# A change to a kernel

A Trainium2 kernel in Tile for eight cores. Each change is traced through the code before it is run; then its result is given, and at the end why.

## The inputs

From the reference program:

~~~python
kernel_name = 'mk_seq_preln_d1_jaxref_r8_4b14d4'
_drawn_inputs = setup_float32
def setup_float32(seed: int=0):
    np.random.seed(seed)
    _w = jnp.asarray
    def _L0_attn_setup():
        import jax, jax.numpy as jnp
        import numpy as np
        HEADS = 16
        def _fm(t):
            return jax.nn.elu(t) + 1.0
        key = jax.random.key(0)
        ks = jax.random.split(key, 9)
        B, N, D = (4, 1024, 128)
        s = 1.0 / np.sqrt(D)
        return {'x': jax.random.normal(ks[0], (B, N, D), dtype=jnp.float32), 'wq': jax.random.normal(ks[1], (D, D), dtype=jnp.float32) * s, 'bq': jnp.zeros((D,), dtype=jnp.float32), 'wk': jax.random.normal(ks[2], (D, D), dtype=jnp.float32) * s, 'bk': jnp.zeros((D,), dtype=jnp.float32), 'wv': jax.random.normal(ks[3], (D, D), dtype=jnp.float32) * s, 'bv': jnp.zeros((D,), dtype=jnp.float32), 'wo': jax.random.normal(ks[4], (D, D), dtype=jnp.float32) * s, 'bo': jnp.zeros((D,), dtype=jnp.float32)}
    _L0_attn_in = _L0_attn_setup()
    def _L0_ffn_setup():
        import jax, jax.numpy as jnp
        import numpy as np
        B, S, D, E, F = (2, 256, 128, 8, 512)
        key = jax.random.key(0)
        ks = jax.random.split(key, 4)
        return {'hidden_states': jax.random.normal(ks[0], (B, S, D), dtype=jnp.float32), 'Wr': jax.random.normal(ks[1], (D, E), dtype=jnp.float32) * (1.0 / np.sqrt(D)), 'W1': jax.random.normal(ks[2], (E, D, F), dtype=jnp.float32) * (1.0 / np.sqrt(D)), 'b1': jnp.zeros((E, F), dtype=jnp.float32), 'W2': jax.random.normal(ks[3], (E, F, D), dtype=jnp.float32) * (1.0 / np.sqrt(F)), 'b2': jnp.zeros((E, D), dtype=jnp.float32)}
    _L0_ffn_in = _L0_ffn_setup()
    _d = {'L0_attn_x': _L0_attn_in['x'], 'L0_attn_wq': _L0_attn_in['wq'], 'L0_attn_bq': _L0_attn_in['bq'], 'L0_attn_wk': _L0_attn_in['wk'], 'L0_attn_bk': _L0_attn_in['bk'], 'L0_attn_wv': _L0_attn_in['wv'], 'L0_attn_bv': _L0_attn_in['bv'], 'L0_attn_wo': _L0_attn_in['wo'], 'L0_attn_bo': _L0_attn_in['bo'], 'L0_ffn_Wr': _L0_ffn_in['Wr'], 'L0_ffn_W1': _L0_ffn_in['W1'], 'L0_ffn_b1': _L0_ffn_in['b1'], 'L0_ffn_W2': _L0_ffn_in['W2'], 'L0_ffn_b2': _L0_ffn_in['b2']}
    _x0 = _d['L0_attn_x']
    _d['L0_attn_x'] = jax.random.normal(jax.random.fold_in(jax.random.key(0), 1), (4, 512, 128), dtype=_x0.dtype)
    del _x0
    return _d
def setup_float32(seed=0):
    import zlib
    import numpy as np
    out = dict(_drawn_inputs(seed))
    spreads = {'L0_attn_bq': (0.0, 2.0),
     'L0_attn_bk': (0.0, 2.0),
     'L0_attn_bv': (0.0, 0.1),
     'L0_attn_bo': (0.0, 0.1),
     'L0_ffn_b1': (0.0, 0.314),
     'L0_ffn_b2': (0.0, 0.1)}
    factors = {}
    for name, (base, spread) in spreads.items():
        noise = np.random.default_rng([zlib.crc32(name.encode()), seed]).standard_normal(out[name].shape)
        drawn = base * np.exp(spread * noise) if base else spread * noise
        out[name] = jnp.asarray(drawn.astype(out[name].dtype))
    for name, factor in factors.items():
        out[name] = (out[name] * factor).astype(out[name].dtype)
    return out
def setup_inputs():
    return {k: jnp.asarray(v).astype(jnp.bfloat16) for k, v in setup_float32(0).items()}
~~~

## The kernel

This version passes the check below.

~~~python
from concourse import bass, mybir
F32 = mybir.dt.float32
BF = mybir.dt.bfloat16
U32 = mybir.dt.uint32
ACT = mybir.ActivationFunctionType
ALU = mybir.AluOpType
def input_shard_spec():
    return {"L0_attn_x": (("core_a", "core_b"), None, None)}
def kernel(tc, ins, outs):
    nc = tc.nc
    out = outs[0]
    W = {k.replace("L0_attn_", "").replace("L0_ffn_", ""): v[tuple(slice(None) for _ in v.shape)] for k, v in ins.items()}
    V, S, T, G, Y = nc.vector, nc.scalar, nc.tensor, nc.gpsimd, nc.sync
    with tc.sbuf_pool(name="sb", bufs=1) as sb, tc.psum_pool(name="ps", bufs=1) as ps:
        def st(shape, dt=BF, name=None):
            return sb.tile(shape, dt, name=name, tag=name)
        def bank(b, shape, name, dt=F32):
            return ps.tile(shape, dt, name=name, tag=f"b{b}")
        xa = st([128, 4, 128], name="xa")
        xo = st([128, 2, 128], name="xo")
        wkv = st([128, 256], name="wkv")
        wq = st([128, 128], name="wq")
        wr = st([128, 8], name="wr")
        WOx = st([128, 264], name="WOx")
        bkv = st([2, 256], name="bkv")
        bq = st([2, 128], name="bq")
        bo = st([128, 1], name="bo")
        b1 = st([8, 512], name="b1")
        b2 = st([8, 128], name="b2")
        w1 = st([128, 8, 512], name="w1")
        w2 = st([128, 8, 512], name="w2")
        xv = W["x"][0].rearrange("(p j) d -> p j d", j=4)
        Y.dma_start(out=xa[:], in_=xv)
        S.preload_act_table_set("natural_log_exp_and_others")
        S.dma_start(out=wkv[:, 128:256], in_=W["wv"])
        Y.dma_start(out=wkv[:, 0:128], in_=W["wk"])
        hsp = Y.partition_id() % 2
        hpe = T.partition_id() % 2
        onesf = st([128, 512], name="onesf")
        V.memset(onesf[:], 1.0)
        V.memset(bkv[:, 0:128], 1.0)
        V.memset(bkv[:, 128:256], 0.0)
        V.memset(bq[:], 1.0)
        Y.dma_start(out=wq[:], in_=W["wq"])
        S.dma_start(out=bkv[0:1, 0:128], in_=W["bk"].unsqueeze(0))
        Y.dma_start(out=bkv[0:1, 128:256], in_=W["bv"].unsqueeze(0))
        S.dma_start(out=bq[0:1, :], in_=W["bq"].unsqueeze(0))
        Y.dma_start(out=xo[:], in_=xv[:, bass.ds(hsp * 2, 2), :])
        S.dma_start(out=WOx[:, 128:256], in_=W["wo"])
        Y.dma_start(out=wr[:], in_=W["Wr"])
        Y.dma_start(out=w1[:], in_=W["W1"].rearrange("e d f -> d e f"))
        Y.dma_start(out=w2[:], in_=W["W2"].rearrange("e (p c) d -> p e (c d)", c=4))
        epsc = st([128, 1], F32, name="epsc")
        epsz = st([128, 1], F32, name="epsz")
        neg1 = st([128, 1], F32, name="neg1")
        V.memset(epsc[:], 1e-5)
        V.memset(neg1[:], -1.0)
        V.memset(epsz[:], 1e-6)
        v1 = st([128, 4, 256], name="v1")
        CW = st([128, 272], name="CW")
        ident = CW[:, 128:256]
        G.affine_select(ident, onesf[:, 0:128], [[-1, 128]], ALU.is_equal, 0.0, base=0, channel_multiplier=1)
        bm = st([128, 128], name="bm")
        bmt = st([128, 128], name="bmt")
        G.affine_select(bmt[:].rearrange("p (a b) -> p a b", b=8), onesf[:, 0:128].rearrange("p (a b) -> p a b", b=8),
                        [[-8, 16], [0, 8]], ALU.is_ge, 0.0, base=0, channel_multiplier=1)
        G.affine_select(bm[:].rearrange("p (a b) -> p a b", b=8), bmt[:].rearrange("p (a b) -> p a b", b=8),
                        [[8, 16], [0, 8]], ALU.is_ge, 0.0, base=7, channel_multiplier=-1)
        io8 = st([128, 8], F32, name="io8")
        G.iota(io8[:], [[1, 8]], base=0, channel_multiplier=0, allow_small_or_imprecise_dtypes=True)
        G.memset(v1[:, :, 128:256], 1.0)
        G.dma_start(out=bo[:], in_=W["bo"].unsqueeze(1))
        G.dma_start(out=b1[:], in_=W["b1"])
        G.dma_start(out=b2[:], in_=W["b2"])
        stt = st([128, 4, 6], F32, name="stt")
        mv = st([128, 4, 2], F32, name="mv")
        lnv = st([128, 4], F32, name="lnv")
        rs = st([128, 4], F32, name="rs")
        xn = st([128, 4, 128], name="xn")
        xnT = st([128, 4, 128], name="xnT")
        for j in range(4):
            V.bn_stats(stt[:, j, :], xa[:, j, :])
            if j % 2:
                V.bn_aggr(mv[:, j - 1, :], stt[:, j - 1, :])
                V.bn_aggr(mv[:, j, :], stt[:, j, :])
                sl = slice(j - 1, j + 1)
                S.activation(lnv[:, sl], mv[:, sl, 1], ACT.Ln, bias=epsc[:], scale=1.0)
                S.activation(rs[:, sl], lnv[:, sl], ACT.Exp, scale=-0.5)
        pT = [bank(0, [128, 2, 128], "pT0", BF), bank(3, [128, 2, 128], "pT1", BF)]
        for j in range(4):
            V.tensor_scalar(xn[:, j, :], xa[:, j, :], mv[:, j, 0:1], rs[:, j:j + 1], ALU.subtract, ALU.mult)
            T.transpose(pT[j // 2][:, j % 2, :], xn[:, j, :], ident)
        S.copy(xnT[:, 0:2, :], pT[0][:])
        V.tensor_copy(xnT[:, 2:4, :], pT[1][:])
        pkv = [bank(1, [128, 2, 256], "pkv0"), bank(2, [128, 2, 256], "pkv1")]
        ek = st([128, 4, 128], name="ek")
        kf = st([128, 4, 128], name="kf")
        for hf in range(2):
            for i in range(2):
                j = 2 * hf + i
                T.matmul(pkv[hf][:, i, :], xnT[:, j, :], wkv[:], start=True, stop=False)
                T.matmul(pkv[hf][:, i, :], onesf[0:2, 0:128], bkv[:], start=False, stop=True)
        pq = bank(4, [128, 256], "pq")
        T.matmul(pq[:], wq[:], xnT[:, bass.ds(hpe * 2, 2), :].rearrange("p a b -> p (a b)"), start=True, stop=False)
        T.matmul(pq[:], bq[:], onesf[0:2, 0:256], start=False, stop=True)
        for hf in range(2):
            sl = slice(2 * hf, 2 * hf + 2)
            S.activation(ek[:, sl, :], pkv[hf][:, :, 0:128], ACT.Exp, bias=neg1[:], scale=1.0)
            V.tensor_copy(v1[:, sl, 0:128], pkv[hf][:, :, 128:256])
            V.scalar_tensor_tensor(kf[:, sl, :], ek[:, sl, :], 1.0, pkv[hf][:, :, 0:128], ALU.min, ALU.max)
        eq_ = st([128, 256], name="eq_")
        qT = st([128, 256], name="qT")
        S.activation(eq_[:], pq[:], ACT.Exp, bias=neg1[:], scale=1.0)
        V.scalar_tensor_tensor(qT[:], eq_[:], 1.0, pq[:], ALU.min, ALU.max)
        pk = bank(5, [128, 2, 128], "pk")
        for j in range(4):
            T.matmul(pk[:], kf[:, j, :], v1[:, j, :], start=(j == 0), stop=(j == 3))
        BD = st([128, 2, 128], name="BD")
        V.tensor_tensor(BD[:], pk[:], bm[:].unsqueeze(1).broadcast_to([128, 2, 128]), ALU.mult)
        V.tensor_scalar(CW[:, 0:128], ident, 1.0 / 128, None, ALU.subtract)
        pset = bank(6, [128, 512], "pset")
        T.matmul(pset[:, 0:8], CW[:, 0:128], wr[:], start=True, stop=True)
        V.tensor_copy(CW[:, 256:264], pset[:, 0:8])
        V.tensor_tensor(CW[:, 264:272], pset[:, 0:8], CW[:, 256:264], ALU.subtract)
        pwT = bank(7, [128, 3, 128], "pwT", BF)
        T.transpose(pwT[:, 0, :], WOx[:, 128:256], ident)
        for t in range(2):
            T.transpose(pwT[:, 1 + t, :], xo[:, t, :], ident)
        woT = st([128, 3, 128], name="woT")
        S.copy(woT[:], pwT[:])
        xoT = woT[:, 1:3, :].rearrange("p a b -> p (a b)")
        pset2 = bank(6, [128, 512], "pset2")
        T.matmul(pset2[:, 0:128], woT[:, 0, :], CW[:, 0:128], start=True, stop=True)
        T.matmul(pset2[:, 128:136], woT[:, 0, :], CW[:, 256:264], start=True, stop=False)
        T.matmul(pset2[:, 128:136], woT[:, 0, :], CW[:, 264:272], start=False, stop=True)
        T.matmul(pset2[0:1, 136:400], bo[:], CW[:, 0:264], start=True, stop=True)
        BO = st([1, 264], name="BO")
        S.copy(WOx[:, 0:128], pset2[:, 0:128])
        S.copy(WOx[:, 256:264], pset2[:, 128:136])
        S.copy(BO[:], pset2[0:1, 136:400])
        p2 = [bank((7, 1)[t], [128, 136], f"p2{t}") for t in range(2)]
        pxT = [bank((0, 2)[t], [128, 128], f"pxT{t}") for t in range(2)]
        for t in range(2):
            ts = slice(128 * t, 128 * t + 128)
            T.matmul(p2[t][:, 0:136], xoT[:, ts], CW[:, 128:264], start=True, stop=False, skip_group_check=True)
            T.matmul(p2[t][:, 128:136], xoT[:, ts], CW[:, 264:272], start=False, stop=False, skip_group_check=True)
            T.matmul(p2[t][:, 0:136], onesf[0:1, 0:128], BO[:, 128:264], start=False, stop=False, skip_group_check=True)
            T.matmul(pxT[t][:], CW[:, 0:128], xoT[:, ts], start=True, stop=False)
            T.matmul(pxT[t][:], BO[:, 0:128], onesf[0:1, 0:128], start=False, stop=False)
        lz = st([128, 2, 128], F32, name="lz")
        zz = st([128, 2, 128], F32, name="zz")
        sc = st([128, 2, 128], name="sc")
        l8 = st([128, 2, 8], F32, name="l8")
        ix = st([128, 2, 8], U32, name="ix")
        eqn = st([128, 2, 8], name="eqn")
        st2 = st([128, 2, 6], F32, name="st2")
        mv2 = st([128, 2, 2], F32, name="mv2")
        ln2 = st([128, 2], F32, name="ln2")
        rn2 = st([128, 2], F32, name="rn2")
        nb = st([128, 2], F32, name="nb")
        ej = st([128, 2, 8], F32, name="ej")
        es = st([128, 2], F32, name="es")
        pmx = st([128, 2], F32, name="pmx")
        dg = st([128, 2, 128], name="dg")
        xc = st([128, 2, 128], name="xc")
        x2s = st([128, 2, 128], F32, name="x2s")
        xm = st([128, 2, 8, 128], name="xm")
        eqT = st([8, 2, 128], name="eqT")
        wsl = st([128, 2, 8], F32, name="wsl")
        h = st([128, 2, 512], name="h")
        acc = st([128, 2, 128], F32, name="acc")
        y = st([128, 2, 128], name="y")
        pdn = []
        for t in range(2):
            ts = slice(128 * t, 128 * t + 128)
            pden = bank((3, 5)[t], [128, 128], f"pden{t}")
            pnum = bank((4, 6)[t], [128, 128], f"pnum{t}")
            T.matmul(pden[:], BD[:, 1, :], qT[:, ts], start=True, stop=True)
            T.matmul(pnum[:], BD[:, 0, :], qT[:, ts], start=True, stop=True)
            pdn.append((pden, pnum))
        for t in range(2):
            S.activation(lz[:, t, :], pdn[t][0][:], ACT.Ln, bias=epsz[:], scale=1.0)
            S.activation(zz[:, t, :], lz[:, t, :], ACT.Exp, scale=-1.0)
            V.tensor_tensor(sc[:, t, :], pdn[t][1][:], zz[:, t, :], ALU.mult)
            T.matmul(p2[t][:, 0:136], sc[:, t, :], WOx[:, 128:264], start=False, stop=True, skip_group_check=True)
            T.matmul(pxT[t][:], WOx[:, 0:128], sc[:, t, :], start=False, stop=True)
        for t in range(2):
            V.bn_stats(st2[:, t, :], p2[t][:, 0:128])
            V.max(l8[:, t, :], p2[t][:, 128:136])
            V.bn_aggr(mv2[:, t, :], st2[:, t, :])
            S.activation(ln2[:, t:t + 1], mv2[:, t, 1:2], ACT.Ln, bias=epsc[:], scale=1.0)
            S.activation(rn2[:, t:t + 1], ln2[:, t:t + 1], ACT.Exp, scale=-0.5)
            V.max_index(ix[:, t, :], l8[:, t, :], p2[t][:, 128:136])
            V.tensor_scalar(eqn[:, t, :], io8[:], ix[:, t, 0:1], None, ALU.is_equal)
            S.copy(xc[:, t, :], pxT[t][:])
            V.tensor_scalar(dg[:, t, :], ident, rn2[:, t:t + 1], None, ALU.mult)
            pe = bank((3, 5)[t], [8, 128], f"peT{t}", BF)
            for g in range(2):
                pm = bank((4, 6)[g], [128, 4, 128], f"pm{t}{g}")
                for i in range(4):
                    T.matmul(pm[:, i, :], eqn[:, t, 4 * g + i:4 * g + i + 1].broadcast_to([128, 128]), dg[:, t, :], start=True, stop=True)
                V.tensor_tensor(xm[:, t, 4 * g:4 * g + 4, :], pm[:], xc[:, t, :].unsqueeze(1).broadcast_to([128, 4, 128]), ALU.mult)
            T.transpose(pe[:], eqn[:, t, :], ident)
            V.tensor_copy(eqT[:, t, :], pe[:])
            V.scalar_tensor_tensor(nb[:, t:t + 1], l8[:, t, 0:1], -1.0, rn2[:, t:t + 1], ALU.mult, ALU.mult)
            S.activation(ej[:, t, :], l8[:, t, :], ACT.Exp, bias=nb[:, t:t + 1], scale=rn2[:, t:t + 1], accum_out=es[:, t:t + 1])
            S.copy(x2s[:, t, :], p2[t][:, 0:128])
            V.reciprocal(pmx[:, t:t + 1], es[:, t:t + 1])
            V.tensor_scalar(wsl[:, t, :], eqn[:, t, :], pmx[:, t:t + 1], None, ALU.mult)
        p1 = [bank((0, 2)[t], [128, 4, 128], f"p1{t}") for t in range(2)]
        for t in range(2):
            for e in range(8):
                for c in range(4):
                    T.matmul(p1[t][:, c, :], w1[:, e, c::4], xm[:, t, e, :], start=(e == 0 and c == 0), stop=False, skip_group_check=True)
            for c in range(4):
                T.matmul(p1[t][:, c, :], b1[:, c::4], eqT[:, t, :], start=False, stop=True, skip_group_check=True)
            S.activation(h[:, t, :], p1[t][:].rearrange("p c t -> p (c t)"), ACT.Gelu)
        for t in range(2):
            pb2 = bank((3, 5)[t], [128, 128], f"pb2{t}")
            T.matmul(pb2[:], eqT[:, t, :], b2[:], start=True, stop=True)
            V.scalar_tensor_tensor(acc[:, t, :], pb2[:], pmx[:, t:t + 1], x2s[:, t, :], ALU.mult, ALU.add)
        groups = [(0, 4), (4, 6), (6, 7), (7, 8)]
        for t in range(2):
            for gi, (a, b) in enumerate(groups):
                po = bank((4, 6, 7, 1)[gi], [128, b - a, 128], f"po{t}{gi}")
                for c in range(4):
                    T.matmul(po[:], h[:, t, 128 * c:128 * c + 128], w2[:, a:b, 128 * c:128 * c + 128], start=(c == 0), stop=(c == 3))
                for e in range(a, b):
                    dst = y[:, t, :] if e == 7 else acc[:, t, :]
                    V.scalar_tensor_tensor(dst, po[:, e - a, :], wsl[:, t, e:e + 1], acc[:, t, :], ALU.mult, ALU.add)
        every = [st([128, 8, 128], name=f"every{t}") for t in range(2)]
        with tc.collective(replica_groups=[list(range(8))], shared_outs=[every[0][:], every[1][:]], sems=2) as cc:
            for t in range(2):
                cc.remote_dma_broadcast_einops(every[t][:], y[:, t, :], remote_sem=cc.sems[t], repeat="R p f -> S p R f")
            for t in range(2):
                cc.wait_inc(cc.sems[t], 16, acquire=[every[t][:]])
        for t in range(2):
            for b in range(4):
                Y.dma_start(out=out[b].rearrange("(p h t) d -> p t h d", h=2, t=2)[:, t], in_=every[t][:, 2 * b:2 * b + 2, :])
~~~

## The check

Each version is built for the chip and then run in the instruction-level simulator with its race detector on. The run must end, and the outputs must be finite and agree with the reference within bounds. A version can fail by a data race, a semaphore race, a deadlock, NaN or inf, wrong values, a read of memory that it has not written, or a refusal by the build. The simulator fills memory that was never written with NaN and refuses most reads of bytes that still belong to an earlier tile. Tile gives a tile its slot at its first write; tiles of one tag take their slots in the order in which the code first writes them, while other ready work may be reordered; a deadlock over slots is found when the kernel is built.

## Change 1, to the kernel above

~~~diff
--- before.py
+++ after.py
@@ -1,4 +1,4 @@
-from concourse import bass, mybir
+from concourse import bass, libnrt, mybir
 F32 = mybir.dt.float32
 BF = mybir.dt.bfloat16
 U32 = mybir.dt.uint32
@@ -45,7 +45,7 @@
         S.dma_start(out=bkv[0:1, 0:128], in_=W["bk"].unsqueeze(0))
         Y.dma_start(out=bkv[0:1, 128:256], in_=W["bv"].unsqueeze(0))
         S.dma_start(out=bq[0:1, :], in_=W["bq"].unsqueeze(0))
-        Y.dma_start(out=xo[:], in_=xv[:, bass.ds(hsp * 2, 2), :])
+        Y.dma_start(out=xo[:], in_=xv[:, bass.ds(hsp, 2, step=2), :])
         S.dma_start(out=WOx[:, 128:256], in_=W["wo"])
         Y.dma_start(out=wr[:], in_=W["Wr"])
         Y.dma_start(out=w1[:], in_=W["W1"].rearrange("e d f -> d e f"))
@@ -101,7 +101,7 @@
                 T.matmul(pkv[hf][:, i, :], xnT[:, j, :], wkv[:], start=True, stop=False)
                 T.matmul(pkv[hf][:, i, :], onesf[0:2, 0:128], bkv[:], start=False, stop=True)
         pq = bank(4, [128, 256], "pq")
-        T.matmul(pq[:], wq[:], xnT[:, bass.ds(hpe * 2, 2), :].rearrange("p a b -> p (a b)"), start=True, stop=False)
+        T.matmul(pq[:].rearrange("p (a b) -> p a b", a=2), wq[:], xnT[:, bass.ds(hpe, 2, step=2), :], start=True, stop=False)
         T.matmul(pq[:], bq[:], onesf[0:2, 0:256], start=False, stop=True)
         for hf in range(2):
             sl = slice(2 * hf, 2 * hf + 2)
@@ -230,10 +230,16 @@
                     V.scalar_tensor_tensor(dst, po[:, e - a, :], wsl[:, t, e:e + 1], acc[:, t, :], ALU.mult, ALU.add)
         every = [st([128, 8, 128], name=f"every{t}") for t in range(2)]
         with tc.collective(replica_groups=[list(range(8))], shared_outs=[every[0][:], every[1][:]], sems=2) as cc:
+            for arm in tc.SwitchCoreId([mybir.EngineType.Pool]):
+                r = arm.logical % 8
+                root = libnrt.PhysicalAddress.from_phys(
+                    libnrt.logical_to_physical_core_id(arm.logical - r, arm.node_id_4), node_id=arm.node_id_4)
+                mask = libnrt.get_dma_mask_from_physical(arm.pa.phys, root.phys)
+                for t in range(2):
+                    cc.remote_dma(every[t][:, r, :], y[:, t, :], remote_sem=cc.sems[t], pid=root.pnc,
+                                  routing_id=root.rid, dma_engine_mask=mask)
             for t in range(2):
-                cc.remote_dma_broadcast_einops(every[t][:], y[:, t, :], remote_sem=cc.sems[t], repeat="R p f -> S p R f")
-            for t in range(2):
-                cc.wait_inc(cc.sems[t], 16, acquire=[every[t][:]])
-        for t in range(2):
-            for b in range(4):
-                Y.dma_start(out=out[b].rearrange("(p h t) d -> p t h d", h=2, t=2)[:, t], in_=every[t][:, 2 * b:2 * b + 2, :])
+                cc.wait_inc(cc.sems[t], 96, acquire=[every[t][:]])
+        for t in range(2):
+            Y.dma_start(out=out.rearrange("b (p t h) d -> t p b (h d)", h=2, t=2)[t],
+                        in_=every[t][:].rearrange("p (b h) d -> p b (h d)", h=2))
~~~

### Trace

1. Hunks in order.
   - The import gains `libnrt`.
   - The load of `xo` takes token columns `bass.ds(hsp, 2, step=2)` of `xv` instead of `bass.ds(hsp * 2, 2)`.
   - The `pq` matmul (tag b4, bank 4) reads `xnT[:, bass.ds(hpe, 2, step=2), :]` and writes `pq` through a three-dimensional view.
   - The broadcast becomes a `tc.SwitchCoreId` on Pool, with two `cc.remote_dma` calls per core into `every[t][:, r, :]` at `root`. The `cc.wait_inc` target goes from 16 to 96 on `cc.sems[0]` and `cc.sems[1]`.
   - Eight output DMAs become two, with a different token order.

2. `xo` load. `xv` is `"(p j) d -> p j d"` with j=4, so column j of partition p is token 4p+j. For hsp=0 the columns are 0 and 2; for hsp=1 they are 1 and 3. The largest index is 1+2=3, inside 4. The shape remains [128, 2, 128], and each run is still 128 contiguous bf16. Half t of a core with parity h now holds token 4p+2t+h. The bytes named stay inside the tensor; the closing line is `bass.ds(hsp, 2, step=2)` with `hsp = Y.partition_id() % 2`.

3. `pq` matmul. Do the queries use the same tokens as the residual? `xnT` column j is the transpose of `xn[:, j, :]`, which is token 4p+j. With hpe=0 the moving operand is [128, 2, 128] from j=0 and 2, and with hpe=1 from j=1 and 3. `hpe` and `hsp` are both `partition_id() % 2`, so the parity agrees.
   - The strided pair cannot be merged into one dimension, and the new line no longer merges it.
   - The output view is 2x128 over `pq[128, 256]`: 256 fp32, 1 KiB, one bank.
   - `start=True` clears the bits over bank 4 on all four quadrants and writes all 256 columns. The bias matmul then accumulates into the same 256 columns through the flat view.
   - Column 128t+p is token 4p+2t+h, as in `xoT`, whose slice `ts` is `128 * t` onward.
   
   Queries and residual match. Keys and values use all four columns in any order, so they are not altered.

4. Output map. `every[t]` is [128, 8, 128]; slot r holds sender r's `y[:, t, :]`. The old stores took slots `2 * b:2 * b + 2` for batch b, so r = 2b+h. The new view `"p (b h) d -> p b (h d)"` gives the same b and h.
   - On the DRAM side `"b (p t h) d -> t p b (h d)"` places token 4p+2t+h at (t, p, b, h), which is the token of step 2.
   - Grouping (h d) is legal because h steps 128 elements and d steps 1 over 128, so each run is 256 contiguous elements.
   - The shapes are [128, 4, 256] on both sides, with partitions in dim 0. For t=0 tokens 4p and 4p+1 are written, and for t=1 tokens 4p+2 and 4p+3. Together they cover 512 tokens per batch with no overlap.
   
   The permutation is consistent from load to store.

5. Destination of the remote DMAs. `r = arm.logical % 8`, and `root` is built from `arm.logical - r`.
   - Core 0: r=0, root 0, slot 0.
   - Core 3: r=3, root 0, slot 3.
   - Core 7: r=7, root 0, slot 7.
   
   All eight arms name logical core 0 of the group through `pid=root.pnc` and `routing_id=root.rid`. The slots are disjoint, 128 bf16 per partition each, so the eight senders do not collide on core 0. The source `y[:, t, :]` is fully written by the e==7 step of the last group before Tile lets the send read it. The sends are legal for their memory, since both ends are SBUF.

6. Increment count. Is 96 reachable at core 0? The old line waited for 16 with eight senders, which is 2 per sender for each t. That fits a broadcast that divides 16 DMA engines over 8 destinations. The Trainium skill (the DMA page) says each engine a DMA uses posts its own strongly ordered +1, and only the full count means that the data has landed. Now the per-sender count depends on `dma_engine_mask=mask`. 96 is an average of 12 engines over eight senders, for instance 4x16 + 4x8. The body of `get_dma_mask_from_physical` is not printed, so this sum cannot be formed for certain. If it is exactly 96, core 0 is released with all its slots landed. That part remains open.

7. The other cores. Which increments reach `cc.sems[t]` on core 3? The wait is `cc.wait_inc(cc.sems[t], 96, acquire=[every[t][:]])`. It stands after the `for arm` loop and under no core condition, so every core issues it for t=0 and t=1.
   - The only increments in the new text are `remote_sem=cc.sems[t]` of `cc.remote_dma`, and each accompanies a write aimed at `root`.
   - No arm ever has core 1 to 7 as root: for r=1..7, `arm.logical - r` is 0.
   - Values on core 3: start 0, after all eight senders finish 0, required 96. The same holds for both semaphores on cores 1, 2, 4, 5, 6 and 7.
   
   The removed line `remote_dma_broadcast_einops(... repeat="R p f -> S p R f")` was what gave each core its 16. Nothing printed replaces it away from the root.

8. Could a local increment on the sender meet the wait? A sender-side increment of `cc.sems[t]` is not written in the call. Even if each send raised the sender's own semaphore, one send per t uses at most 16 engines, which is 16 of 96. The non-root wait would still not be met.

9. What follows on a non-root core. The two output DMAs on `Y` read `every[t]` after the acquire, so they never start there. If the wait were somehow passed, slots of `every[t]` on those cores would have no writer at all, because only core 0 receives. The hang is met before that read.

10. Neighbours. On Pool the switch arms come after earlier setup work such as `G.dma_start(out=b2[:], ...)`, with no dependence back on the output stage. The PSUM tag order is unchanged, since no tile was added or moved. SBUF tiles keep their shapes, so space does not grow.

11. Weighing. The token permutation (steps 2 to 4) holds. The 96 at core 0 is plausible but not provable from the printed lines. The waits on cores 1 to 7 lack any increment on every schedule, and an incorrect 96 at the root would end the same way or release early. The certain fault is the unconditional wait for 96 on seven cores whose semaphores remain at 0. The forecast is a hang.

Verdict before the run: it deadlocks (chance of passing: 14 in 100).

### Result

The version deadlocked.

~~~text
concourse.bass_interp.DeadlockException: Deadlock detected!
 Core 4 deadlocked waiting for Sem101 (collective_0_88), sem=0 is_ge 96 in instruction I-3892
 Core 4 deadlocked waiting for Sem97 (barrier_Pool_Activation_PE_DVE_SP_release), sem=0 is_ge 1 in instruction I-2836
~~~

## Trying a fix

Step 7 found this: `sem=0 is_ge 96` on core 4 is the count `wait_inc` declares for a core no send targets. The `Y` output reads need it; the `Sem97` barrier wait likely follows. Every core stores `out`, so the send must again reach all eight, adding 16 each.

~~~diff
--- before.py
+++ after.py
@@ -231,14 +231,8 @@
         every = [st([128, 8, 128], name=f"every{t}") for t in range(2)]
         with tc.collective(replica_groups=[list(range(8))], shared_outs=[every[0][:], every[1][:]], sems=2) as cc:
-            for arm in tc.SwitchCoreId([mybir.EngineType.Pool]):
-                r = arm.logical % 8
-                root = libnrt.PhysicalAddress.from_phys(
-                    libnrt.logical_to_physical_core_id(arm.logical - r, arm.node_id_4), node_id=arm.node_id_4)
-                mask = libnrt.get_dma_mask_from_physical(arm.pa.phys, root.phys)
-                for t in range(2):
-                    cc.remote_dma(every[t][:, r, :], y[:, t, :], remote_sem=cc.sems[t], pid=root.pnc,
-                                  routing_id=root.rid, dma_engine_mask=mask)
             for t in range(2):
-                cc.wait_inc(cc.sems[t], 96, acquire=[every[t][:]])
+                cc.remote_dma_broadcast_einops(every[t][:], y[:, t, :], remote_sem=cc.sems[t], repeat="R p f -> S p R f")
+            for t in range(2):
+                cc.wait_inc(cc.sems[t], 16, acquire=[every[t][:]])
         for t in range(2):
             Y.dma_start(out=out.rearrange("b (p t h) d -> t p b (h d)", h=2, t=2)[t],
~~~

Each of eight senders adds 2 to every receiver's semaphore, so 16 is reached on all cores and all slots of `every[t]` are filled before the stores. The interleaved tokens of `xo` and `pq` and the two merged output DMAs stay. The remaining risk is a slip in that token order or in the merged view, which the hang hid; the index map 4p+2t+h agrees at load, matmul and store, so a pass is likely. Chance of passing: 91 in 100.

The patched version passed the check.

The run confirms that the broadcast with 16 ends the hang and that the token order and merged stores give right values; it was not run on a chip. The patch cures the fault but gives up the gather to `root`, leaving the `libnrt` import idle. "so the send must again reach all eight" is stronger than the hang alone requires: the count could be announced in the root's arm alone, since the join then pads the other arms up to it, with a local writer of `every[t]` elsewhere. Those cores would then not store the gathered result in `out`; whether the check would accept that is not printed, and no printed run tests it.

## Why change 1 failed

The rule that decides the case: a count announced with `cc.wait_inc` has to be reached on each core that announces it. By default the call executes nothing by itself; this core's later reads and writes of `every[t]` and the kernel's end wait for the count. That comes from the tools' settled behaviour. A chip would hang too: the Trainium skill's page on debugging hangs names unsatisfiable semaphore waits as a usual cause. Before the change each of eight senders added 2 on every core.

The trace in hindsight. The forecast was right. Step 7 decided it: all increments go to `root`, and the message shows the result for core 4. One wording there is loose: "every core issues it" holds for the announcement, but `cc.wait_inc` only declares the count; the later reads of `every[t]` and the kernel's end do the waiting.

Step 6 left the sum of 96 open because the mask's body is not printed. No printed run settles it: the patched version drops the masks and the 96. The split 4x16 + 4x8 remains a guess. That step's 2 per sender for the broadcast is right.

Step 9's second fault, unwritten slots on non-root cores, was not run. The patched version lacks it, because the broadcast writes all eight slots on every core. The token order of steps 2 to 4 is supported by the pass, which keeps it. One detail of step 2 is wrong: "each run is still 128 contiguous bf16". The old `bass.ds(hsp * 2, 2)` took two adjacent columns, 256 contiguous elements per partition; only the new stepped slice has runs of 128. Nothing in the verdict rests on it.

To carry over. When a broadcast becomes a gather to one root, list for each core which increments reach its own semaphore and compare that with every count announced on that core. Then check that cores which receive nothing still have a writer for each buffer they read afterwards.
